# A change to a kernel

A Trainium2 kernel in raw Bass. Each change is traced through the code before it is run; then its result is given, and at the end why.

## The inputs

The reference program's inputs, by name, type and shape:

~~~text
x: float32 [2, 256, 128]
ctx_1024: float32 [2, 512, 128]
mask_BxS2_bk0: bool [2, 512]
L0_attn_Wq: float32 [128, 128]
L0_attn_Wk: float32 [128, 128]
L0_attn_Wv: float32 [128, 128]
L0_attn_Wp: float32 [128, 128]
L0_attn_bp: float32 [128]
L0_attn_conv_w: float32 [128, 3]
L0_attn_conv_b: float32 [128]
L0_xattn_Wq_c: float32 [128, 128]
L0_xattn_bq_c: float32 [128]
L0_xattn_Wk_s: float32 [128, 128]
L0_xattn_bk_s: float32 [128]
L0_xattn_Wv_s: float32 [128, 128]
L0_xattn_bv_s: float32 [128]
L0_xattn_Wq_s: float32 [128, 128]
L0_xattn_bq_s: float32 [128]
L0_xattn_Wk_c: float32 [128, 128]
L0_xattn_bk_c: float32 [128]
L0_xattn_Wv_c: float32 [128, 128]
L0_xattn_bv_c: float32 [128]
L0_xattn_Wg: float32 [128, 256]
L0_xattn_bg: float32 [128]
L0_ffn_gate_w: float32 [64, 128]
L0_ffn_gate_bias: float32 [64]
L0_ffn_eg_w: float32 [64, 64, 128]
L0_ffn_eu_w: float32 [64, 64, 128]
L0_ffn_ed_w: float32 [64, 128, 64]
L0_ffn_sg_w: float32 [128, 128]
L0_ffn_su_w: float32 [128, 128]
L0_ffn_sd_w: float32 [128, 128]
L1_attn_w_q: float32 [128, 16, 64]
L1_attn_w_k: float32 [128, 16, 64]
L1_attn_w_v: float32 [128, 16, 64]
L1_attn_w_o: float32 [128, 16, 64]
L1_xattn_Wq: float32 [128, 128]
L1_xattn_bq: float32 [128]
L1_xattn_Wk: float32 [128, 128]
L1_xattn_bk: float32 [128]
L1_xattn_Wv: float32 [128, 128]
L1_xattn_bv: float32 [128]
L1_xattn_Wo: float32 [128, 128]
L1_xattn_bo: float32 [128]
L1_ffn_router_w: float32 [8, 128]
L1_ffn_w_fc: float32 [8, 128, 512]
L1_ffn_b_fc: float32 [8, 512]
L1_ffn_w_proj: float32 [8, 512, 128]
L1_ffn_b_proj: float32 [8, 128]
~~~

## The kernel

This version passes the check below. Parts that the changes do not touch are left out, as marked.

~~~python
from contextlib import ExitStack
import numpy as np
import concourse.bass as bass
from concourse import mybir
F32 = mybir.dt.float32
F32R = mybir.dt.float32r
U8 = mybir.dt.uint8
ALU = mybir.AluOpType
ACT = mybir.ActivationFunctionType
AX = mybir.AxisListType.X
D = 128
NB = 2
S = 256
SC = 512
T = NB * S
C = NB * SC
TT = T // 128
HD = 8
NH = 16
E0, I0 = 64, 64
G0, TG0, K0 = 8, 4, 6
NP = E0 // 2
KQ = 64
HP = NH // 2
E1, H1, K1 = 8, 512, 2
HC = H1 // 128
NEG = -1.0e30
IDENT = [("ident", D)]
FRONT = [("xT", T), ("WkvT", 2 * D), ("WqT", D)]
LOCAL = [("conv", 4), ("blocks", D), ("heads", NH), ("x_tok", T), ("WpT", D)]
CROSS = [("ctxT", C), ("KsT_w", D), ("QsT_w", D), ("Vs_w", D), ("QcT_w", D), ("KcT_w", D), ("Vc_w", D),
         ("gate_w", 2 * D), ("cols", 5)]
ROUTE = [("gw", E0), ("reset8", TT * G0), ("reset64", TT * E0), ("rw", E1)]
HEADS = [("wo", NH * KQ), ("causal", 128), ("half", 2)]
MASKED = [("Kr_w", 4 * D), ("Qr_w", 4 * D), ("V_w", D), ("O_w", D), ("qb", 4), ("kb", 4), ("sel", 5)]
PACKS = {"ident": IDENT, "front": FRONT, "local": LOCAL, "cross": CROSS, "route": ROUTE, "heads": HEADS, "masked": MASKED}
ROWS = [("bp", D), ("bvs", D), ("bvc", D), ("gbias", E0), ("bv", D), ("bo", D)]
SEL_LO_Q, SEL_LO_K, SEL_MASK, SEL_MAX, SEL_MAXES = range(5)
REPS = 3
HROWS = 32
ROW_MAX, ROW_MASK = REPS * HD, REPS * HD + 1
VW = HD + 1
def width(pack):
    return sum(n for _, n in pack)
def build(nc, packs, rows, bproj, maskin, pairs_w, heads_w, up_w, down_w, out):
    with ExitStack() as ctx:
# ... lines 47 to 53 left out
        def sb(name, shape, dt=F32, stack=ctx):
            return stack.enter_context(nc.sbuf_tensor(name, shape, dt))
        def sem(name):
            return ctx.enter_context(nc.semaphore(name))
        psum = ctx.enter_context(nc.psum_tensor("psum", [128, 8, 512], F32))
        pk = {n: sb("pk_" + n, [128, width(p)]) for n, p in PACKS.items() if n not in ("front", "local", "cross")}
        rowb = sb("rowb", [128, width(ROWS)])
        bpj = sb("bpj", [E1, D])
        maskb = sb("maskb", [128, C], U8)
        x_tok = sb("x_tok", [128, TT, D])
        res = sb("res", [128, TT, D])
        stats = sb("stats", [128, TT, 6])
        mv = sb("mv", [128, TT, 2])
        vare = sb("vare", [128, TT])
        rstd = sb("rstd", [128, TT])
        mhalf = sb("minus_half", [128, TT])
        one1 = sb("one", [128, 1])
        unused = sb("table_load_output", [128, 1])
        xT = sb("xT_f32", [128, T])
        xh = sb("xh", [128, T], F32R)
        xl = sb("xl", [128, T], F32R)
        identr = sb("identr", [128, 128], F32R)
        causr = sb("causr", [128, 128], F32R)
        KX = sb("k4_packed", [128, 4, C], F32R)
# ... lines 78 to 105 left out
        def place(n):
            o = 0
            for name, w in PACKS[n]:
                at[name] = pk[n][:, o:o + w]
                o += w
# ... lines 111 to 116 left out
        ident = at["ident"]
# ... lines 118 to 121 left out
        s_rstd = sem("rstd_powed")
        s_xn = sem("x_tile_normed")
        s_xT = sem("x_transposed")
        s_xh = sem("x_hi")
        s_xl = sem("x_lo")
        s_out = sem("output_stored")
        s_dve = sem("dve_step")
        s_pool = sem("pool_step")
        s_mh = sem("minus_half_set")
        block = ctx.enter_context(nc.Block())
        count = {"dve": 0, "pool": 0}
        def dstep(dve, ins):
            count["dve"] += 1
            ins.then_inc(s_dve, 1)
            dve.wait_ge(s_dve, count["dve"])
        def pstep(pool, ins):
            count["pool"] += 1
            ins.then_inc(s_pool, 1)
            pool.wait_ge(s_pool, count["pool"])
        def tiles(ap, n=TT):
            return ap.rearrange("p (t d) -> p t d", t=n)
        Y = tiles(psum[:, 7, :])
        def norm_vector(dve, n, zz=Y):
            dve.wait_ge(s_y, n + 1)
            for i in range(TT):
                ins = dve.bn_stats(stats[:, i, :], zz[:, i, :])
            dstep(dve, ins)
            for i in range(TT):
                ins = dve.bn_aggr(mv[:, i, :], stats[:, i, :])
            dstep(dve, ins)
            dve.tensor_scalar(vare[:], mv[:, :, 1], 1e-5, None, ALU.add).then_inc(s_var, 1)
            dve.wait_ge(s_rstd, n + 1)
            for i in range(TT):
                dve.tensor_scalar(x_tok[:, i, :], zz[:, i, :], mv[:, i, 0:1], rstd[:, i:i + 1],
                                  ALU.subtract, ALU.mult).then_inc(s_xn, 1)
        def norm_pool(pool, n):
            pool.wait_ge(s_var, n + 1)
            if n == 0:
                pool.wait_ge(s_mh, 1)
            pool.tensor_tensor(rstd[:], vare[:], mhalf[:], ALU.pow).then_inc(s_rstd, 1)
        def norm_tensor(pe, n):
            for i in range(TT):
                pe.wait_ge(s_xn, n * TT + i + 1)
                ins = pe.transpose(psum[:, 6, i * 128:i * 128 + 128], x_tok[:, i, :], ident)
            ins.then_inc(s_xT, 1)
        def norm_scalar(act, n):
            act.wait_ge(s_xT, n + 1)
            act.activation(xT[:] if n == 0 else xh[:], psum[:, 6, :], ACT.Copy).then_inc(s_xh, 1)
        def load_table(act, func):
            act.activation(unused[:], one1[:], func)
        def norm_lo(dve, n):
            dve.wait_ge(s_xh, n + 1)
            dve.tensor_tensor(xl[:], psum[:, 6, :], xh[:].bitcast(F32), ALU.subtract).then_inc(s_xl, 1)
        def residual_first(pe, r):
            pe.matmul(psum[:, 7, :], ident, r.rearrange("p t d -> p (t d)"), start=True, stop=False,
                      skip_group_check=True)
        def three(pe, out_, wh, wl, ah, al, start=True, stop=True, skip=False):
            pe.matmul(out_, wh, ah, start=start, stop=False, skip_group_check=skip)
            pe.matmul(out_, wl, ah, start=False, stop=False, skip_group_check=skip)
            return pe.matmul(out_, wh, al, start=False, stop=stop, skip_group_check=skip)
        def three_early(pe, n, out_, wh, wl):
            pe.wait_ge(s_xh, n + 1)
            pe.matmul(out_, wh, xh[:], start=True, stop=False)
            pe.matmul(out_, wl, xh[:], start=False, stop=False)
            pe.wait_ge(s_xl, n)
            return pe.matmul(out_, wh, xl[:], start=False, stop=True)
        kmin = sb("kmin", [128, TT, D], stack=early)
        kphi = sb("kphi", [128, TT, D], stack=early)
        qmin = sb("qmin", [128, T], stack=early)
        qphi = sb("qphi", [128, T], stack=early)
        v_one = sb("v_one", [128, TT, D + 1], stack=early)
# ... lines 193 to 219 left out
        def context_kq(pe, k):
            w, h = (at["KsT_w"], at["QsT_w"])[k // 2], k % 2
            if k == 0:
                pe.wait_ge(s_in["cross"], 16)
            if k >= 2:
                pe.wait_ge(s_cev, k - 1)
            pe.matmul(psum[:, 4 + k % 2, :], w, at["ctxT"][:, h * 512:h * 512 + 512],
                      start=True, stop=True).then_inc(s_cps, 1)
        def stage0_tensor(pe):
            pe.wait_ge(s_in["front"], 16)
            for a in range(2):
# ... lines 231 to 233 left out
                ins.then_inc(s_kv, 1)
            pe.matmul(psum[:, 0, :], at["WqT"], at["xT"], start=True, stop=True).then_inc(s_q, 1)
            pe.wait_ge(s_phi, 1)
            pe.wait_ge(s_v, 1)
# ... lines 238 to 276 left out
        def mask_rows(dve):
            sel = at["sel"]
            dve.wait_ge(s_in["mask"], 16)
            dve.wait_ge(s_in["masked"], 16)
            dstep(dve, dve.tensor_scalar(km[:], maskb[:], -NEG, NEG, ALU.mult, ALU.add))
            dve.tensor_scalar(kones[:], km[:], sel[:, SEL_MASK:SEL_MASK + 1], sel[:, SEL_MAXES:SEL_MAXES + 1],
                              ALU.mult, ALU.add).then_inc(s_mk, 1)
        def stage0_vector(dve):
            dve.wait_ge(s_kv, 1)
            dve.tensor_scalar(kmin[:], tiles(psum[:, 1, :]), 0.0, None, ALU.min).then_inc(s_km, 1)
            dve.wait_ge(s_ke, 1)
            dve.scalar_tensor_tensor(kphi[:], tiles(psum[:, 1, :]), 0.0, kmin[:], ALU.max, ALU.add).then_inc(s_phi, 1)
            dve.wait_ge(s_q, 1)
            dve.tensor_scalar(qmin[:], psum[:, 0, :], 0.0, None, ALU.min).then_inc(s_km, 1)
            dve.wait_ge(s_ke, 2)
            dve.scalar_tensor_tensor(qphi[:], psum[:, 0, :], 0.0, qmin[:], ALU.max, ALU.add).then_inc(s_phi, 1)
# ... lines 293 to 337 left out
        def stage0_pool(pool):
# ... lines 339 to 341 left out
            pool.wait_ge(s_in["ident"], 16)
            pool.tensor_tensor(identr[:], ident, one1[:].broadcast_to([128, 128]), ALU.mult).then_inc(s_ir, 1)
            pool.wait_ge(s_in["local"], 16)
            pool.wait_ge(s_in["rows"], 16)
            pool.tensor_tensor(res[:], tiles(at["x_tok"]),
                               at["bp"].rearrange("p (o d) -> p o d", o=1).broadcast_to([128, TT, D]),
                               ALU.add).then_inc(s_res, 1)
# ... lines 349 to 369 left out
        def k4_tensor(pe, n, bank):
            if n >= 6:
                pe.wait_ge(s_k4a, n - 1)
            c = slice(n % 2 * 512, n % 2 * 512 + 512)
            pe.matmul(psum[:, bank, :], at["Kr_w"][:, n // 2 * D:n // 2 * D + D], at["ctxT"][:, c],
                      start=True, stop=False)
            pe.matmul(psum[:, bank, :], identr[:], kones[:, c], start=False, stop=True).then_inc(s_k4, 1)
        def k4_scalar(act, n, bank):
            act.wait_ge(s_k4, n + 1)
            if n >= 4:
                act.wait_ge(s_k4d, n - 3)
            bias = at["kb"][:, n // 2:n // 2 + 1]
            act.activation(kxf[:, n % 4, :], psum[:, bank, :], ACT.Identity, bias=bias)
            act.activation(kxr[:, n % 4, :], psum[:, bank, :], ACT.Identity, bias=bias).then_inc(s_k4a, 1)
        def k4_pool(pool, n, part):
            if part == 0:
                pool.wait_ge(s_k4a, n + 1)
                pstep(pool, pool.tensor_tensor(
                    kxr[:, n % 4, :].bitcast(F32), kxr[:, n % 4, :].bitcast(F32),
                    at["sel"][:, SEL_LO_K:SEL_LO_K + 1].broadcast_to([128, 512]), ALU.mult))
            else:
                pool.tensor_tensor(KX[:, n // 2, n % 2 * 512:n % 2 * 512 + 512], kxr[:, n % 4, :].bitcast(F32),
                                   kxf[:, n % 4, :], ALU.add).then_inc(s_k4d, 1)
        def v4_tensor(pe):
            for i in range(C // 128):
                ins = pe.matmul(psum[:, (4, 6)[i // 4], i % 4 * 128:i % 4 * 128 + 128],
                                at["ctxT"][:, i * 128:i * 128 + 128], at["V_w"], start=True, stop=True)
                if i % 4 == 3:
                    ins.then_inc(s_v4, 1)
        def v4_scalar(act):
            for a in range(2):
                act.wait_ge(s_v4, a + 1)
                act.activation(vf[:, 4 * a:4 * a + 4, :, :],
                               psum[:, (4, 6)[a], :].rearrange("p (t h d) -> p t h d", t=4, h=NH),
                               ACT.Copy).then_inc(s_v4a, 1)
        def v4_pool(pool):
            pool.wait_ge(s_v4a, 2)
            pool.tensor_tensor(Vx[:, :, :, 0:HD], vf,
                               at["bv"].rearrange("p (o h d) -> p o h d", o=1, h=NH).broadcast_to([128, 8, NH, HD]),
                               ALU.add).then_inc(s_vp, 1)
# ... lines 410 to 443 left out
        s_o2c = sem("context_attended_copied")
        s_g = sem("gate_summed")
        s_gt = sem("gate_tanh")
        s_mix = sem("gated")
        s_hbg = sem("half_gate_bias")
        BK2 = [0, 1, 7, 2]
        def s2_at(k):
            return psum[:, BK2[k // 2], k % 2 * S:k % 2 * S + S]
        def stage1_tensor(pe):
            pe.wait_ge(s_xh, 1)
            pe.matmul(psum[:, 0, :], at["QcT_w"], xT[:], start=True, stop=True).then_inc(s_p1, 1)
            pe.matmul(psum[:, 1, :], at["KcT_w"], xT[:], start=True, stop=True).then_inc(s_p1, 1)
            pe.wait_ge(s_p1c, 1)
            pe.wait_ge(s_cev, 4)
            pe.wait_ge(s_cvd, 1)
            for i in range(TT):
                pe.matmul(psum[:, 3 + i, :], QcT[:, i * 128:i * 128 + 128], KsT[:, i // 2 * SC:i // 2 * SC + SC],
                          start=True, stop=True).then_inc(s_s1, 1)
            for i in range(TT):
# ... lines 463 to 515 left out
        def stage1_scalar(act):
            for k, dst in enumerate((QcT, KcT)):
                act.wait_ge(s_p1, k + 1)
                act.activation(dst[:], psum[:, k, :], ACT.Identity,
                               bias=at["cols"][:, 2 + k:3 + k]).then_inc(s_p1c, 1)
            for i in range(TT):
                act.wait_ge(s_m1, i + 1)
# ... lines 523 to 528 left out
            for b in range(NB):
                act.wait_ge(s_t1, b + 1)
                act.activation(P1T[:, b, :, :].rearrange("p (a j) s -> p a (j s)", a=2),
                               psum[:, 3 + 2 * b:5 + 2 * b, :], ACT.Copy).then_inc(s_t1c, 1)
            stage2_early_scalar(act)
            act.wait_ge(s_o1, 1)
            act.activation(c2s[:], psum[:, 3, :], ACT.Copy).then_inc(s_o1c, 1)
            act.wait_ge(s_o2, 1)
            act.activation(s2c[:], psum[:, 4, :], ACT.Copy).then_inc(s_o2c, 1)
            act.wait_ge(s_g, 1)
            act.wait_ge(s_hbg, 1)
            act.activation(gth[:], psum[:, 6, :], ACT.Tanh, bias=hbg[:, 0:1], scale=0.5).then_inc(s_gt, 1)
            for n in range(2, 4):
                k4_scalar(act, n, n - 2)
            norm_scalar(act, 1)
        def stage1_vector(dve):
            dve.tensor_scalar(hbg[:], at["cols"][:, 4:5], 0.5, None, ALU.mult).then_inc(s_hbg, 1)
            for i in range(TT):
                dve.wait_ge(s_s1, i + 1)
                dstep(dve, dve.tensor_reduce(mx1[:, i:i + 1], psum[:, 3 + i, :], AX, ALU.max))
                dve.tensor_scalar(mx1[:, i:i + 1], mx1[:, i:i + 1], -SCALE1, None, ALU.mult).then_inc(s_m1, 1)
            dve.wait_ge(s_p1, 3)
            dve.tensor_tensor(Vc[:], tiles(psum[:, 2, :]),
                              at["bvc"].rearrange("p (o d) -> p o d", o=1).broadcast_to([128, TT, D]),
                              ALU.add).then_inc(s_p1v, 1)
            for k in range(4):
                dve.wait_ge(s_s2, k + 1)
                m = mx2[:, 2 * k:2 * k + 2]
                dstep(dve, dve.tensor_reduce(m, psum[:, BK2[k], :].rearrange("p (a s) -> p a s", a=2), AX, ALU.max))
                dve.tensor_scalar(m, m, -SCALE1, None, ALU.mult).then_inc(s_m2, 1)
            dve.wait_ge(s_e1, TT)
            dstep(dve, dve.reciprocal(sm1[:], sm1[:]))
            for i in range(TT):
                dve.tensor_scalar(P1[:, i, :], P1[:, i, :], sm1[:, i:i + 1], None, ALU.mult).then_inc(s_n1, 1)
            dve.wait_ge(s_e2, 8)
            dstep(dve, dve.reciprocal(sm2[:], sm2[:]))
# ... lines 565 to 581 left out
        def stage1_pool(pool):
            constants_pool(pool)
            norm_pool(pool, 1)
# ... lines 585 to 614 left out
        LOOPS = (NP - 4) // 4
        def bc(ap, n):
            return ap.rearrange("p (a o) -> p a o", o=1).broadcast_to([128, ap.shape[1], n])
# ... lines 618 to 633 left out
        def normalised(dve, v, chosen, n, eps, done):
            c_ = comb[:].rearrange("p t e -> p (t e)")[:, 0:TT * n].rearrange("p (t e) -> p t e", t=TT)
            dstep(dve, dve.tensor_tensor(c_, v, chosen, ALU.mult))
            dstep(dve, dve.tensor_reduce(wsum[:], c_, AX, ALU.add))
            if eps:
                dstep(dve, dve.tensor_scalar(wsum[:], wsum[:], eps, None, ALU.add))
            dstep(dve, dve.reciprocal(wsum[:], wsum[:]))
            dve.tensor_tensor(c_, c_, bc(wsum[:], n), ALU.mult).then_inc(done, 1)
        def load_pair(sp, p, slot):
            sp.dma_start(raw[:, slot, :], pairs_w[p + 1, :, :]).then_inc(s_gu[slot], 16)
        def stage2_sync(sp):
            for p in range(-1, 3):
                load_pair(sp, p, p % 4)
            with sp.Fori(0, LOOPS) as it:
                for j in range(4):
                    sp.wait_ge(s_wlo, it * 4 + j + 1)
                    load_pair(sp, it * 4 + j + 3, (j + 3) % 4)
            sp.wait_ge(s_wlo, NP - 3)
            load_pair(sp, NP - 1, (NP - 1) % 4)
        def constants_pool(pool):
            pool.wait_ge(s_in["route"], 16)
            pstep(pool, pool.tensor_copy(gwh[:], at["gw"]))
            pool.tensor_tensor(gwl[:], at["gw"], gwh[:].bitcast(F32), ALU.subtract)
            pstep(pool, pool.tensor_copy(rwh[:], at["rw"]))
            pool.tensor_tensor(rwl[:], at["rw"], rwh[:].bitcast(F32), ALU.subtract)
            pool.wait_ge(s_in["heads"], 16)
            pool.tensor_copy(causr[:], at["causal"]).then_inc(s_const, 1)
        def pair_lo(pool, p, slot):
            pool.wait_ge(s_whi, p + 2)
            pool.tensor_tensor(wlo[:, slot, :], raw[:, slot, 0:384], whi[:, slot, 0:384].bitcast(F32),
                               ALU.subtract).then_inc(s_wlo, 1)
# ... lines 665 to 685 left out
        def pair_h_hi(act, p, par):
            act.wait_ge(s_h, p + 2)
            act.activation(hhi[:, par, :], hh[:, par, :], ACT.Copy).then_inc(s_hhi, 1)
        def pair_hi(act, slot, turn):
            act.wait_ge(s_gu[slot], turn * 16 + 16)
            act.activation(whi[:, slot, :], raw[:, slot, :], ACT.Copy).then_inc(s_whi, 1)
        def pair_silu(act, p, par):
            act.wait_ge(s_pg, p + 2)
            act.wait_ge(s_h1, p)
            act.activation(sg[:, par, :], psum[:, par, :], ACT.Silu).then_inc(s_silu, 1)
        def stage2_early_scalar(act):
            for p in range(-1, 2):
                pair_hi(act, p % 4, 0)
        def stage2_scalar(act):
            act.wait_ge(s_lg, 1)
            act.activation(score[:], psum[:, 5, 0:TT * E0].rearrange("p (t e) -> p t e", t=TT), ACT.Tanh,
                           scale=0.5).then_inc(s_th, 1)
            act.wait_ge(s_pg, 1)
            act.activation(sg[:, 1, :], psum[:, 1, :], ACT.Silu).then_inc(s_silu, 1)
# ... lines 705 to 709 left out
            act.wait_ge(s_cT, 1)
            act.activation(combT[:], psum[:, 6, :], ACT.Copy).then_inc(s_combT, 1)
            pair_h_hi(act, -1, 1)
            with act.Fori(0, LOOPS) as it:
# ... lines 714 to 725 left out
            act.wait_ge(s_d, NP + 1)
            act.activation(moeT[:], psum[:, 6, :], ACT.Copy).then_inc(s_mT, 1)
            norm_scalar(act, 2)
        def pair_h1(dve, p, par):
            dve.wait_ge(s_silu, p + 2)
            dve.wait_ge(s_pu, p + 2)
            dve.tensor_tensor(h1[:, par, :], psum[:, 2 + par, :], sg[:, par, :], ALU.mult).then_inc(s_h1, 1)
        def pair_h(dve, p, par):
            dve.wait_ge(s_pc, p + 1)
            dve.wait_ge(s_h1, p + 2)
            if not isinstance(p, int) or p > 0:
                dve.wait_ge(s_hhi, p)
            dve.tensor_tensor(hh[:, par, :], psum[:, 4 + par, :], h1[:, par, :], ALU.mult).then_inc(s_h, 1)
        def pair_h_lo(dve, p, par):
            dve.wait_ge(s_hhi, p + 2)
            dve.tensor_tensor(hlo[:, par, :], hh[:, par, :], hhi[:, par, :].bitcast(F32), ALU.subtract).then_inc(s_hlo, 1)
        def stage2_vector(dve):
            dve.wait_ge(s_th, 1)
# ... lines 744 to 755 left out
            dstep(dve, dve.tensor_copy(combhl[:, :, 0:E0].bitcast(F32R), comb[:]))
            dve.tensor_tensor(combhl[:, :, E0:2 * E0], comb[:], combhl[:, :, 0:E0], ALU.subtract).then_inc(s_comb, 1)
            pair_h1(dve, -1, 1)
            dve.wait_ge(s_h1, 1)
# ... lines 760 to 775 left out
        def pair_gate_up(pe, p, slot, par):
            pe.wait_ge(s_wlo, p + 2)
            if not isinstance(p, int) or p > 0:
                pe.wait_ge(s_h1, p)
            three(pe, psum[:, par, :], whi[:, slot, 0:128], wlo[:, slot, 0:128], xh[:], xl[:]).then_inc(s_pg, 1)
            three(pe, psum[:, 2 + par, :], whi[:, slot, 128:256], wlo[:, slot, 128:256], xh[:], xl[:]).then_inc(s_pu, 1)
        def pair_spread(pe, p, slot, par):
            if not isinstance(p, int) or p > 1:
                pe.wait_ge(s_h, p)
            pe.matmul(psum[:, 4 + par, :], whi[:, slot, 384:512], combT[:], start=True, stop=True).then_inc(s_pc, 1)
        def pair_down(pe, p, slot, par, first=False, last=False):
            pe.wait_ge(s_hlo, p + 2)
            three(pe, psum[:, 6, :], whi[:, slot, 256:384], wlo[:, slot, 256:384], hhi[:, par, :], hlo[:, par, :],
                  start=first, stop=last, skip=True).then_inc(s_d, 1)
        def stage2_tensor(pe):
            pe.wait_ge(s_xh, 2)
            pe.wait_ge(s_const, 1)
            for i in range(TT):
                t, o_ = slice(i * 128, i * 128 + 128), psum[:, 5, i * E0:i * E0 + E0]
                pe.matmul(o_, xh[:, t], gwh[:], start=True, stop=False)
                pe.matmul(o_, xh[:, t], gwl[:], start=False, stop=False)
                pe.wait_ge(s_xl, 1)
                ins = pe.matmul(o_, xl[:, t], gwh[:], start=False, stop=True)
            ins.then_inc(s_lg, 1)
            pair_gate_up(pe, -1, 3, 1)
            pair_gate_up(pe, 0, 0, 0)
            v4_tensor(pe)
            pe.wait_ge(s_v4a, 1)
            k4_tensor(pe, 4, 4)
            pe.wait_ge(s_v4a, 2)
            k4_tensor(pe, 5, 6)
            k4_tensor(pe, 6, 4)
            k4_tensor(pe, 7, 6)
            residual_first(pe, x_tok[:])
            pe.wait_ge(s_k4a, 8)
            pe.wait_ge(s_comb, 1)
            for i in range(TT):
                ins = pe.transpose(psum[:, 6, i * 128:i * 128 + 128], combhl[:, i, :], ident)
            ins.then_inc(s_cT, 1)
            pair_gate_up(pe, 1, 1, 1)
            pe.wait_ge(s_combT, 1)
            pair_spread(pe, 0, 0, 0)
            pair_down(pe, -1, 3, 1, first=True)
            pair_spread(pe, 1, 1, 1)
            with pe.Fori(0, LOOPS) as it:
                for j in range(4):
                    pair_gate_up(pe, it * 4 + j + 2, (j + 2) % 4, j % 2)
                    pair_down(pe, it * 4 + j, j, j % 2)
                    pair_spread(pe, it * 4 + j + 2, (j + 2) % 4, j % 2)
            for p in range(NP - 4, NP):
                if p + 2 < NP:
                    pair_gate_up(pe, p + 2, (p + 2) % 4, p % 2)
                pair_down(pe, p, p % 4, p % 2, last=p == NP - 1)
                if p + 2 < NP:
                    pair_spread(pe, p + 2, (p + 2) % 4, p % 2)
            pe.wait_ge(s_mT, 1)
            for i in range(TT):
                ins = pe.matmul(Y[:, i, :], moeT[:, i * 128:i * 128 + 128], ident, start=False, stop=True,
                                skip_group_check=True)
            ins.then_inc(s_y, 1)
            norm_tensor(pe, 2)
        UN = 2 * HP
# ... lines 838 to 840 left out
        QS = sb("q_heads_scaled", [128, HP, T], stack=late)
        KS = sb("k_heads", [128, HP, T], stack=late)
        VS = sb("v_heads", [128, TT, HP, 128], stack=late)
        PP = sb("probs", [128, 3, 2, 384], stack=late)
        PT = sb("probs_T", [128, 2, 2, 384], stack=late)
# ... lines 846 to 865 left out
        heads_o = at["wo"].rearrange("p (n w) -> p n w", n=HP)
        FIRST = [j for p in range(4) for j in (("q", p), ("k", p))] + [("v", i) for i in range(TT)]
        FIRST += [j for p in range(4, HP) for j in (("q", p), ("k", p))]
        PROJ = FIRST + [("v", TT + i) for i in range(TT)]
        PBANK = [j % 6 for j in range(len(FIRST))] + [4, 5, 6, 4]
        by_act = [kind == "q" or (kind == "v" and n in (0, 2)) for kind, n in PROJ]
        def copied(j):
            return (s_ja, sum(by_act[:j + 1])) if by_act[j] else (s_jd, j + 1 - sum(by_act[:j + 1]))
        def stage3_sync(sp):
            sp.wait_ge(s_xn, 2 * TT)
            sp.wait_ge(s_k4d, 8)
            for p in range(HP):
                sp.dma_start(wsr[:, p, :], heads_w[p, :, :]).then_inc(s_wsr[p], 16)
        def head_split(pool, p):
            pool.wait_ge(s_wsr[p], 16)
            pstep(pool, pool.tensor_copy(wsh[:, p, :], wsr[:, p, :]))
            pool.tensor_tensor(wsl[:, p, :], wsr[:, p, :], wsh[:, p, :].bitcast(F32), ALU.subtract).then_inc(s_ws, 1)
        def head_norm(pool, u):
            w = u % 3
            pool.wait_ge(s_rs, u + 1)
            pool.tensor_tensor(PP[:, w, :, 0:256], PP[:, w, :, 0:256], bc(rsum[:, u % 2, 0:2], 256), ALU.mult)
            pool.tensor_tensor(PP[:, w, :, 256:384], PP[:, w, :, 256:384], bc(rsum[:, u % 2, 2:4], 128),
                               ALU.mult).then_inc(s_nr, 1)
        def stage3_early_pool(pool):
            for p in range(5):
                head_split(pool, p)
        def stage3_pool(pool):
            for p in range(5, HP):
                head_split(pool, p)
            for u in range(UN):
                head_norm(pool, u)
                if u == 4:
                    q4_weights_hi(pool)
                if u == 6:
                    q4_weights_lo(pool)
                if u == 8:
                    pool.memset(mxt[:], 0.0).then_inc(s_mz, 1)
            norm_pool(pool, 3)
        def head_project(pe, j):
# ... lines 905 to 910 left out
            if kind == "v":
                t, h = slice(n % TT * 128, n % TT * 128 + 128), n // TT * 4
                pe.wait_ge(s_ws, h + 4)
                if PBANK[j] == 6:
                    pe.wait_ge(s_xl, 2)
                wh, wl = wsh[:, h:h + 4, 256:384], wsl[:, h:h + 4, 256:384]
                pe.matmul(o_, xh[:, t], wh, start=True, stop=False)
                pe.matmul(o_, xh[:, t], wl, start=False, stop=False)
                pe.matmul(o_, xl[:, t], wh, start=False, stop=True).then_inc(s_jp, 1)
            else:
                w = slice(0, 128) if kind == "q" else slice(128, 256)
# ... lines 922 to 924 left out
                else:
                    three(pe, o_, wsh[:, n, w], wsl[:, n, w], xh[:], xl[:]).then_inc(s_jp, 1)
        def head_scores(pe, u):
            p, b, k = u // 2, u % 2, u % 2 * 2
# ... lines 929 to 976 left out
        def head_output(pe, u):
            p, b = u // 2, u % 2
            pe.wait_ge(s_ot, u + 1)
            for i in range(2):
                ins = pe.matmul(Y[:, 2 * b + i, :], OTs[:, u % 2, i * 128:i * 128 + 128], heads_o[:, p, :],
                                start=False, stop=p == HP - 1, skip_group_check=True)
            ins.then_inc(s_op if u < UN - 1 else s_y, 1)
        def stage3_tensor(pe):
            for j in range(len(FIRST)):
# ... lines 986 to 1016 left out
        def stage3_scalar(act):
            load_table(act, ACT.Exp)
            for j, (kind, n) in enumerate(PROJ):
                if by_act[j]:
                    act.wait_ge(s_jp, j + 1)
                    if kind == "q":
                        act.activation(QS[:, n, :], psum[:, PBANK[j], :], ACT.Copy, scale=SCALE3).then_inc(s_ja, 1)
                    else:
                        act.activation(VS[:, n % TT, n // TT * 4:n // TT * 4 + 4, :],
                                       psum[:, PBANK[j], :].rearrange("p (a d) -> p a d", a=4),
                                       ACT.Copy).then_inc(s_ja, 1)
            for u in range(UN):
                head_exps(act, u)
            norm_scalar(act, 3)
        def head_copy(dve, j):
            kind, n = PROJ[j]
            dve.wait_ge(s_jp, j + 1)
            if kind == "k":
                dve.tensor_copy(KS[:, n, :], psum[:, PBANK[j], :]).then_inc(s_jd, 1)
            else:
                dve.tensor_copy(VS[:, n % TT, n // TT * 4:n // TT * 4 + 4, :],
                                psum[:, PBANK[j], :].rearrange("p (a d) -> p a d", a=4)).then_inc(s_jd, 1)
        def head_max(dve, u):
            k = u % 2 * 2
            dve.wait_ge(s_S, u + 1)
            if u >= 2:
                dve.wait_ge(s_ex, u - 1)
            dve.tensor_reduce(nmx[:, u % 2, 0:2], psum[:, k:k + 2, 0:256], AX, ALU.max, negate=True)
            dve.tensor_reduce(nmx[:, u % 2, 2:4], psum[:, k:k + 2, 256:384], AX, ALU.max, negate=True).then_inc(s_mx, 1)
        def head_inverse(dve, u):
            dve.wait_ge(s_ex, u + 1)
            if u >= 2:
                dve.wait_ge(s_nr, u - 1)
            dve.reciprocal(rsum[:, u % 2, :], sums[:, u % 2, :]).then_inc(s_rs, 1)
        def head_turn_copy(dve, u):
            dve.wait_ge(s_pt, u + 1)
            if u >= 2:
                dve.wait_ge(s_pv, u - 1)
            dve.tensor_copy(PT[:, u % 2, :, :], psum[:, 4:6, 0:384]).then_inc(s_ptc, 1)
        def head_out_copy(dve, u):
            dve.wait_ge(s_pv, u + 1)
            if u >= 2:
                dve.wait_ge(s_op, u - 1)
            dve.tensor_copy(OTs[:, u % 2, :], psum[:, 6, 0:256]).then_inc(s_ot, 1)
# ... lines 1061 to 1081 left out
        STEPS = 2 * 4
        QBANK = (7, 4, 5, 6)
        KBANK = (4, 5, 7)
# ... lines 1085 to 1098 left out
        s_xo = sem("attended4_normed")
        s_x4t = sem("attended4_turned")
        s_x4c = sem("attended4_turned_copied")
        O4 = tiles(psum[:, 2, :]).rearrange("p t (h w) -> p t h w", h=4)
        def q4_weights_hi(pool):
            pstep(pool, pool.tensor_copy(Qrh[:], at["Qr_w"]))
        def q4_weights_lo(pool):
            pool.tensor_tensor(Qrl[:], at["Qr_w"], Qrh[:].bitcast(F32), ALU.subtract).then_inc(s_qw, 1)
        def stage4_pool(pool):
            pool.wait_ge(s_xn, 4 * TT)
            pool.tensor_tensor(res[:], x_tok[:],
                               at["bo"].rearrange("p (o d) -> p o d", o=1).broadcast_to([128, TT, D]),
                               ALU.add).then_inc(s_res, 1)
            norm_pool(pool, 4)
        def q4_project(pe, t):
            w = slice(t * D, t * D + D)
            three(pe, psum[:, QBANK[t], :], Qrh[:, w], Qrl[:, w], xh[:], xl[:]).then_inc(s_qp, 1)
        def q4_scores(pe, m):
            t, b, i, pair = m // 8, m // 4 % 2, m // 2 % 2, 1 - m % 2
# ... lines 1118 to 1149 left out
        def q4_turn(pe, s):
            pe.wait_ge(s_xm, min(4 * s + 5, 4 * STEPS) if s else 4)
            for i in range(2):
                ins = pe.transpose(psum[:, 0 if s else 7, i * 128:i * 128 + 128], mxt[:, s % 2, i, :], ident)
            ins.then_inc(s_xt, 1)
# ... lines 1155 to 1184 left out
        def v4_turn(pe, t):
            pe.wait_ge(s_xc, t + 1)
            pe.wait_ge(s_xm, min(8 * t + 18, 4 * STEPS))
            if t:
                pe.wait_ge(s_xo, t)
            for i in range(TT):
                ins = pe.transpose(psum[:, 2, i * 128:i * 128 + 128], OS[:, i * 128:i * 128 + 128], ident)
            ins.then_inc(s_xr, 1)
# ... lines 1193 to 1234 left out
        def stage4_scalar(act):
            act.wait_ge(s_in["masked"], 16)
            def q_copy(t):
                act.wait_ge(s_qp, t + 1)
                b = at["qb"][:, t:t + 1]
                act.activation(xq[t], psum[:, QBANK[t], :], ACT.Identity, bias=b)
                act.activation(rq[:, t, :], psum[:, QBANK[t], :], ACT.Identity, bias=b).then_inc(s_qe, 1)
            def o_copy(t):
                act.wait_ge(s_xp, 4 * t + 4)
                act.activation(OS[:], psum[:, 6, :], ACT.Copy).then_inc(s_xc, 1)
            for t in range(4):
                q_copy(t)
            for n in range(8 * STEPS):
                act.wait_ge(s_ST, n + 1)
                if n >= PS4:
                    act.wait_ge(s_xp, (n - PS4) // 4 + 1)
                act.activation(P4[:, n % PS4, :], psum[:, KBANK[n % 3], :], ACT.Exp, scale=SCALE4).then_inc(s_xe, 1)
                if n % 16 == 3 and n > 16:
                    o_copy(n // 16 - 1)
            o_copy(3)
            act.wait_ge(s_x4t, 1)
            act.activation(aT4[:], psum[:, 0, :], ACT.Copy).then_inc(s_x4c, 1)
            norm_scalar(act, 4)
        def stage4_vector(dve):
            dve.wait_ge(s_mz, 1)
            def q_split(t):
                dve.wait_ge(s_qe, t + 1)
                dve.scalar_tensor_tensor(Yq[:, t, :], rq[:, t, :].bitcast(F32), at["sel"][:, SEL_LO_Q:SEL_LO_Q + 1],
                                         xq[t], ALU.mult, ALU.add).then_inc(s_qy, 1)
            def maxima(m):
                s, i, pair = m // 4, m // 2 % 2, 1 - m % 2
                dve.wait_ge(s_xs, m + 1)
                if s >= 2 and m % 4 == 0:
                    dve.wait_ge(s_xt, s - 1)
                rows = mxt[:, s % 2, i, :].rearrange("p (h r) -> p h r", h=4)
                dve.tensor_reduce(rows[:, 2 * pair:2 * pair + 2, ROW_MAX], psum[:, 2 * (m % 2):2 * (m % 2) + 2, :], AX,
                                  ALU.max).then_inc(s_xm, 1)
            def put_max(s):
                dve.wait_ge(s_xt, s + 1)
                if s == 0:
                    dve.wait_ge(s_qy, 1)
                t, q = s // 2, slice(s % 2 * S, s % 2 * S + S)
                dve.scalar_tensor_tensor(Qx[:, t, q], psum[:, 0 if s else 7, 0:S], at["sel"][:, SEL_MAX:SEL_MAX + 1],
                                         Yq[:, t, q].bitcast(F32), ALU.mult, ALU.add).then_inc(s_xq, 1)
            def norm_heads(t):
                dve.wait_ge(s_xr, t + 1)
                dstep(dve, dve.reciprocal(rs4[:], O4[:, :, :, HD]))
                dve.tensor_tensor(att4[:, :, t * 32:t * 32 + 32].rearrange("p t (h d) -> p t h d", h=4),
                                  O4[:, :, :, 0:HD],
                                  rs4[:].rearrange("p t (h o) -> p t h o", o=1).broadcast_to([128, TT, 4, HD]),
                                  ALU.mult).then_inc(s_xo, 1)
# ... lines 1286 to 1311 left out
        OS = sb("attended4_T_raw", [128, T], stack=late6)
# ... lines 1313 to 1321 left out
        acc = sb("experts_summed", [128, TT, D], stack=late5)
# ... lines 1323 to 1336 left out
        s_fc = sem("expert_hidden_chunk_summed")
        s_ge = sem("expert_hidden_chunk_gelu")
        s_pj = sem("expert_output")
        s_ac = sem("expert_added")
        def load_up(sp, e, slot):
            sp.dma_start(upr[:, slot, :], up_w[e, :, :]).then_inc(s_up[slot], 16)
        def load_down(sp, e, slot):
            sp.dma_start(dnr[:, slot, :], down_w[e, :, :]).then_inc(s_dn[slot], 16)
        def stage5_sync(sp):
            sp.wait_ge(s_xn, 4 * TT)
            for e in range(2):
                load_up(sp, e, e)
                load_down(sp, e, e)
            with sp.Fori(0, E1 // 2 - 1) as it:
                for j in range(2):
                    sp.wait_ge(s_fb, it * 2 + j + 1)
                    load_up(sp, it * 2 + j + 2, j)
                    sp.wait_ge(s_pj, it * 2 + j + 1)
                    load_down(sp, it * 2 + j + 2, j)
        def expert_split(pool, e, par, turn):
            pool.wait_ge(s_up[par], turn * 16 + 16)
            pool.tensor_tensor(fch[:, par, :], upr[:, par, 0:H1], one1[:].broadcast_to([128, H1]),
                               ALU.mult).then_inc(s_fh, 1)
            pool.wait_ge(s_fh, e + 1)
            pool.tensor_tensor(fcl[:, par, :], upr[:, par, 0:H1], fch[:, par, :].bitcast(F32),
                               ALU.subtract).then_inc(s_fl, 1)
            pool.tensor_tensor(fcb[:, par, :], upr[:, par, H1:H1 + HC], one1[:].broadcast_to([128, HC]),
                               ALU.mult).then_inc(s_fb, 1)
        def stage5_pool(pool):
            expert_split(pool, 0, 0, 0)
            expert_split(pool, 1, 1, 0)
            with pool.Fori(0, E1 // 2 - 1) as it:
                for j in range(2):
                    pool.wait_ge(s_ge, it * 8 + j * 4 + 4)
                    expert_split(pool, it * 2 + j + 2, j, it + 1)
            norm_pool(pool, 5)
        def expert_up(pe, e, par, first=False):
            pe.wait_ge(s_fl, e + 1)
            for c in range(HC):
                if not first:
                    pe.wait_ge(s_ge, (e - 1) * 4 + c + 1)
                w = slice(c * 128, c * 128 + 128)
                three(pe, psum[:, c, :], fch[:, par, w], fcl[:, par, w], xh[:], xl[:]).then_inc(s_fc, 1)
        def expert_down(pe, e, par, turn):
            pe.wait_ge(s_dn[par], turn * 16 + 16)
            pe.wait_ge(s_ge, e * 4 + 4)
            pe.wait_ge(s_ac, e if isinstance(e, int) else e + 1)
            for i in range(TT):
                for c in range(HC):
                    ins = pe.matmul(psum[:, 4 + par, i * 128:i * 128 + 128], hT[:, par, c, i * 128:i * 128 + 128],
                                    dnr[:, par, c * D:c * D + D], start=c == 0, stop=c == HC - 1)
            ins.then_inc(s_pj, 1)
        def stage5_tensor(pe):
            pe.wait_ge(s_xh, 5)
            pe.wait_ge(s_xl, 4)
            for i in range(TT):
                t = slice(i * 128, i * 128 + 128)
                ins = three(pe, psum[:, 5, i * E1:i * E1 + E1], xh[:, t], xl[:, t], rwh[:], rwl[:])
            ins.then_inc(s_l5, 1)
            expert_up(pe, 0, 0, first=True)
            with pe.Fori(0, E1 // 2 - 1) as it:
                for j in range(2):
                    expert_up(pe, it * 2 + j + 1, 1 - j)
                    expert_down(pe, it * 2 + j, j, it)
            pe.wait_ge(s_c5, 1)
            for i in range(TT):
                ins = pe.transpose(psum[0:E1, 6, i * 128:i * 128 + 128], comb5[:, i, :], ident)
            ins.then_inc(s_c5t, 1)
            expert_up(pe, E1 - 1, 1)
            expert_down(pe, E1 - 2, 0, E1 // 2 - 1)
            pe.wait_ge(s_c5c, 1)
            pe.wait_ge(s_in["bproj"], 16)
            for i in range(TT):
                ins = pe.matmul(Y[:, i, :], cT5[:, i * 128:i * 128 + 128], bpj[:], start=True, stop=True)
            ins.then_inc(s_y, 1)
            expert_down(pe, E1 - 1, 1, E1 // 2 - 1)
        def expert_gelu(act, e, par):
            act.wait_ge(s_fb, e + 1)
            for c in range(HC):
                act.wait_ge(s_fc, e * 4 + c + 1)
                act.activation(hT[:, par, c, :], psum[:, c, :], ACT.Gelu_apprx_tanh,
                               bias=fcb[:, par, c:c + 1]).then_inc(s_ge, 1)
        def stage5_scalar(act):
            act.wait_ge(s_d5, 1)
            act.activation(p5[:], p5[:], ACT.Exp).then_inc(s_e5, 1)
            load_table(act, ACT.Gelu_apprx_tanh)
            expert_gelu(act, 0, 0)
            with act.Fori(0, E1 // 2 - 1) as it:
                for j in range(2):
                    expert_gelu(act, it * 2 + j + 1, 1 - j)
            act.wait_ge(s_c5t, 1)
            act.activation(cT5[:], psum[0:E1, 6, :], ACT.Copy).then_inc(s_c5c, 1)
            expert_gelu(act, E1 - 1, 1)
        def expert_add(dve, e, par):
            dve.wait_ge(s_ac, e + 1)
            dve.wait_ge(s_pj, e + 1)
            for i in range(TT):
                ins = dve.scalar_tensor_tensor(acc[:, i, :], psum[:, 4 + par, i * 128:i * 128 + 128],
                                               comb5e[:, i, e, :], acc[:, i, :], ALU.mult, ALU.add)
            ins.then_inc(s_ac, 1)
        comb5 = comb[:].rearrange("p t e -> p (t e)")[:, 0:TT * E1].rearrange("p (t e) -> p t e", t=TT)
        comb5e = comb[:].rearrange("p t e -> p (t e)")[:, 0:TT * E1].rearrange("p (t e o) -> p t e o", t=TT, o=1)
        def stage5_vector(dve):
            lg = psum[:, 5, 0:TT * E1].rearrange("p (t e) -> p t e", t=TT)
            dve.wait_ge(s_l5, 1)
            dstep(dve, dve.tensor_reduce(mx5[:], lg, AX, ALU.max))
            dve.tensor_tensor(p5[:], lg, bc(mx5[:], E1), ALU.subtract).then_inc(s_d5, 1)
            dve.tensor_copy(acc[:], x_tok[:]).then_inc(s_ac, 1)
            dve.wait_ge(s_e5, 1)
            dstep(dve, dve.tensor_reduce(mx5[:], p5[:], AX, ALU.add))
# ... lines 1447 to 1465 left out
        def _(sp):
            for n in ("front", "ident", "local"):
                sp.dma_start(pk[n][:], packs[n]).then_inc(s_in[n], 16)
            sp.dma_start(rowb[:], rows.broadcast_to([128, width(ROWS)])).then_inc(s_in["rows"], 16)
            sp.dma_start(maskb[:], maskin.broadcast_to([128, C])).then_inc(s_in["mask"], 16)
            sp.dma_start(bpj[:], bproj).then_inc(s_in["bproj"], 16)
            for n in ("cross", "masked", "route", "heads"):
                sp.dma_start(pk[n][:], packs[n]).then_inc(s_in[n], 16)
            stage2_sync(sp)
            stage3_sync(sp)
            stage5_sync(sp)
            for i in range(0, TT, 2):
                sp.wait_ge(s_xn, (6 - 1) * TT + i + 2)
                sp.dma_start(out[:, i:i + 2, :], x_tok[:, i:i + 2, :]).then_inc(s_out, 16)
            sp.wait_ge(s_out, 32)
        @block.tensor
        def _(pe):
            stage0_tensor(pe)
            stage1_tensor(pe)
            stage2_tensor(pe)
            stage3_tensor(pe)
            stage4_tensor(pe)
            stage5_tensor(pe)
        @block.vector
        def _(dve):
            stage0_vector(dve)
            stage1_vector(dve)
            stage2_vector(dve)
            stage3_vector(dve)
            stage4_vector(dve)
            stage5_vector(dve)
        @block.scalar
        def _(act):
            stage0_scalar(act)
            stage1_scalar(act)
            stage2_scalar(act)
            stage3_scalar(act)
            stage4_scalar(act)
            stage5_scalar(act)
        @block.gpsimd
        def _(pool):
            stage0_pool(pool)
            stage1_pool(pool)
            stage2_pool(pool)
            stage3_pool(pool)
            stage4_pool(pool)
            stage5_pool(pool)
def kernel(**inputs):
# ... lines 1514 to 1517 left out
    def col(v):
        return v.reshape(-1, 1)
    def tok(v):
        return v.reshape(-1, 128, v.shape[-1]).transpose(1, 0, 2).reshape(128, -1)
# ... lines 1522 to 1533 left out
    def packed_heads(w):
        w4 = np.zeros((4, 4, HROWS // HD, HD, w.shape[-1]), f)
        w4[:, :, :REPS] = w.reshape(4, 4, 1, HD, -1)
        return w4.reshape(4, 128, -1)
    def packed_w(w):
        return packed_heads(w).transpose(2, 0, 1).reshape(128, -1)
    def packed_b(b):
        return packed_heads(b.reshape(D, 1))[:, :, 0].T
# ... lines 1542 to 1581 left out
    aps = {n: nc.dram_tensor(n, a.shape, mybir.dt.from_np(a.dtype), kind="ExternalInput").ap()
           for n, a in arrays.items()}
    out = nc.dram_tensor("out", (T, D), F32, kind="ExternalOutput").ap()
# ... lines 1585 to 1590 left out
~~~

## The check

Each version is built for the chip and then run in the instruction-level simulator with its race detector on. The run must end, and the outputs must be finite and agree with the reference within bounds. A version can fail by a data race, a semaphore race, a deadlock, NaN or inf, wrong values, a read of memory that it has not written, or a refusal by the build. The simulator fills memory that was never written with NaN and refuses most reads of bytes that still belong to an earlier tile. The race detector takes semaphore waits and drains, with what follows from them, as order. Queue order serves between TensorE's matmuls and transposes, except in the row-tile case below; on another engine it does not order a compute instruction's write after an earlier compute instruction's read, whatever the distance. It also counts as data races, when nothing orders them, two engines on one PSUM bank and 32-partition quadrant, reads included; two matmuls from different row tiles of one tiling mode into one bank and quadrant; and two Pool instructions in which different Q7 cores both read or both write the same 16 partitions, the cores being counted from each operand's start partition. A wait on an engine's compute instruction covers its earlier compute instructions. Most reads of SBUF or PSUM bytes last written under another tensor's name are refused, padding included.

## Change 1, to the kernel above

~~~diff
--- before.py
+++ after.py
@@ -128,6 +128,8 @@
         s_dve = sem("dve_step")
         s_pool = sem("pool_step")
         s_mh = sem("minus_half_set")
+        s_nm = sem("x_less_mean")
+        s_xa = sem("x_tile_normed_act")
         block = ctx.enter_context(nc.Block())
         count = {"dve": 0, "pool": 0}
         def dstep(dve, ins):
@@ -141,6 +143,7 @@
         def tiles(ap, n=TT):
             return ap.rearrange("p (t d) -> p t d", t=n)
         Y = tiles(psum[:, 7, :])
+        XB = (0, 2, 5, 0, 0)
         def norm_vector(dve, n, zz=Y):
             dve.wait_ge(s_y, n + 1)
             for i in range(TT):
@@ -150,8 +153,11 @@
                 ins = dve.bn_aggr(mv[:, i, :], stats[:, i, :])
             dstep(dve, ins)
             dve.tensor_scalar(vare[:], mv[:, :, 1], 1e-5, None, ALU.add).then_inc(s_var, 1)
+            for i in (1, 3):
+                ins = dve.tensor_scalar(x_tok[:, i, :], zz[:, i, :], mv[:, i, 0:1], None, ALU.subtract)
+            ins.then_inc(s_nm, 1)
             dve.wait_ge(s_rstd, n + 1)
-            for i in range(TT):
+            for i in (0, 2):
                 dve.tensor_scalar(x_tok[:, i, :], zz[:, i, :], mv[:, i, 0:1], rstd[:, i:i + 1],
                                   ALU.subtract, ALU.mult).then_inc(s_xn, 1)
         def norm_pool(pool, n):
@@ -161,17 +167,29 @@
             pool.tensor_tensor(rstd[:], vare[:], mhalf[:], ALU.pow).then_inc(s_rstd, 1)
         def norm_tensor(pe, n):
             for i in range(TT):
-                pe.wait_ge(s_xn, n * TT + i + 1)
-                ins = pe.transpose(psum[:, 6, i * 128:i * 128 + 128], x_tok[:, i, :], ident)
-            ins.then_inc(s_xT, 1)
+                pe.wait_ge(s_xa if i % 2 else s_xn, n * 2 + i // 2 + 1)
+                ins = pe.transpose(psum[:, (6, XB[n])[i // 2], i * 128:i * 128 + 128], x_tok[:, i, :], ident)
+                if i % 2:
+                    ins.then_inc(s_xT, 1)
+        def norm_tiles(act, n):
+            act.wait_ge(s_nm, n + 1)
+            act.wait_ge(s_rstd, n + 1)
+            for i in (1, 3):
+                act.activation(x_tok[:, i, :], x_tok[:, i, :], ACT.Copy, scale=rstd[:, i:i + 1]).then_inc(s_xa, 1)
         def norm_scalar(act, n):
-            act.wait_ge(s_xT, n + 1)
-            act.activation(xT[:] if n == 0 else xh[:], psum[:, 6, :], ACT.Copy).then_inc(s_xh, 1)
+            norm_tiles(act, n)
+            for h in range(2):
+                act.wait_ge(s_xT, 2 * n + h + 1)
+                c = slice(h * 256, h * 256 + 256)
+                act.activation(xT[:, c] if n == 0 else xh[:, c], psum[:, (6, XB[n])[h], c], ACT.Copy).then_inc(s_xh, 1)
         def load_table(act, func):
             act.activation(unused[:], one1[:], func)
         def norm_lo(dve, n):
-            dve.wait_ge(s_xh, n + 1)
-            dve.tensor_tensor(xl[:], psum[:, 6, :], xh[:].bitcast(F32), ALU.subtract).then_inc(s_xl, 1)
+            for h in range(2):
+                dve.wait_ge(s_xh, 2 * n + h + 1)
+                c = slice(h * 256, h * 256 + 256)
+                ins = dve.tensor_tensor(xl[:, c], psum[:, (6, XB[n])[h], c], xh[:, c].bitcast(F32), ALU.subtract)
+            ins.then_inc(s_xl, 1)
         def residual_first(pe, r):
             pe.matmul(psum[:, 7, :], ident, r.rearrange("p t d -> p (t d)"), start=True, stop=False,
                       skip_group_check=True)
@@ -180,7 +198,7 @@
             pe.matmul(out_, wl, ah, start=False, stop=False, skip_group_check=skip)
             return pe.matmul(out_, wh, al, start=False, stop=stop, skip_group_check=skip)
         def three_early(pe, n, out_, wh, wl):
-            pe.wait_ge(s_xh, n + 1)
+            pe.wait_ge(s_xh, 2 * n + 2)
             pe.matmul(out_, wh, xh[:], start=True, stop=False)
             pe.matmul(out_, wl, xh[:], start=False, stop=False)
             pe.wait_ge(s_xl, n)
@@ -450,7 +468,7 @@
         def s2_at(k):
             return psum[:, BK2[k // 2], k % 2 * S:k % 2 * S + S]
         def stage1_tensor(pe):
-            pe.wait_ge(s_xh, 1)
+            pe.wait_ge(s_xh, 2)
             pe.matmul(psum[:, 0, :], at["QcT_w"], xT[:], start=True, stop=True).then_inc(s_p1, 1)
             pe.matmul(psum[:, 1, :], at["KcT_w"], xT[:], start=True, stop=True).then_inc(s_p1, 1)
             pe.wait_ge(s_p1c, 1)
@@ -788,7 +806,7 @@
             three(pe, psum[:, 6, :], whi[:, slot, 256:384], wlo[:, slot, 256:384], hhi[:, par, :], hlo[:, par, :],
                   start=first, stop=last, skip=True).then_inc(s_d, 1)
         def stage2_tensor(pe):
-            pe.wait_ge(s_xh, 2)
+            pe.wait_ge(s_xh, 4)
             pe.wait_ge(s_const, 1)
             for i in range(TT):
                 t, o_ = slice(i * 128, i * 128 + 128), psum[:, 5, i * E0:i * E0 + E0]
@@ -872,7 +890,8 @@
         def copied(j):
             return (s_ja, sum(by_act[:j + 1])) if by_act[j] else (s_jd, j + 1 - sum(by_act[:j + 1]))
         def stage3_sync(sp):
-            sp.wait_ge(s_xn, 2 * TT)
+            sp.wait_ge(s_xn, 2 * 2)
+            sp.wait_ge(s_xa, 2 * 2)
             sp.wait_ge(s_k4d, 8)
             for p in range(HP):
                 sp.dma_start(wsr[:, p, :], heads_w[p, :, :]).then_inc(s_wsr[p], 16)
@@ -1105,7 +1124,8 @@
         def q4_weights_lo(pool):
             pool.tensor_tensor(Qrl[:], at["Qr_w"], Qrh[:].bitcast(F32), ALU.subtract).then_inc(s_qw, 1)
         def stage4_pool(pool):
-            pool.wait_ge(s_xn, 4 * TT)
+            pool.wait_ge(s_xn, 4 * 2)
+            pool.wait_ge(s_xa, 4 * 2)
             pool.tensor_tensor(res[:], x_tok[:],
                                at["bo"].rearrange("p (o d) -> p o d", o=1).broadcast_to([128, TT, D]),
                                ALU.add).then_inc(s_res, 1)
@@ -1343,7 +1363,8 @@
         def load_down(sp, e, slot):
             sp.dma_start(dnr[:, slot, :], down_w[e, :, :]).then_inc(s_dn[slot], 16)
         def stage5_sync(sp):
-            sp.wait_ge(s_xn, 4 * TT)
+            sp.wait_ge(s_xn, 4 * 2)
+            sp.wait_ge(s_xa, 4 * 2)
             for e in range(2):
                 load_up(sp, e, e)
                 load_down(sp, e, e)
@@ -1387,7 +1408,7 @@
                                     dnr[:, par, c * D:c * D + D], start=c == 0, stop=c == HC - 1)
             ins.then_inc(s_pj, 1)
         def stage5_tensor(pe):
-            pe.wait_ge(s_xh, 5)
+            pe.wait_ge(s_xh, 10)
             pe.wait_ge(s_xl, 4)
             for i in range(TT):
                 t = slice(i * 128, i * 128 + 128)
@@ -1427,6 +1448,7 @@
             act.wait_ge(s_c5t, 1)
             act.activation(cT5[:], psum[0:E1, 6, :], ACT.Copy).then_inc(s_c5c, 1)
             expert_gelu(act, E1 - 1, 1)
+            norm_tiles(act, 5)
         def expert_add(dve, e, par):
             dve.wait_ge(s_ac, e + 1)
             dve.wait_ge(s_pj, e + 1)
@@ -1475,7 +1497,8 @@
             stage3_sync(sp)
             stage5_sync(sp)
             for i in range(0, TT, 2):
-                sp.wait_ge(s_xn, (6 - 1) * TT + i + 2)
+                sp.wait_ge(s_xn, (6 - 1) * 2 + i // 2 + 1)
+                sp.wait_ge(s_xa, (6 - 1) * 2 + i // 2 + 1)
                 sp.dma_start(out[:, i:i + 2, :], x_tok[:, i:i + 2, :]).then_inc(s_out, 16)
             sp.wait_ge(s_out, 32)
         @block.tensor
~~~

### Trace

1. Hunks in order.
- New semaphores `s_nm`, `s_xa`.
- `XB = (0, 2, 5, 0, 0)`: PSUM bank for tiles 2 and 3 of norms 0 to 4.
- `norm_vector`: Vector subtracts the mean of tiles 1, 3 into `x_tok` before `s_rstd`, then finishes tiles 0, 2.
- `norm_tensor`: tiles alternate `s_xn`/`s_xa`; banks 6 and `XB[n]`; `s_xT` twice.
- `norm_tiles` (new): Scalar multiplies tiles 1, 3 by `rstd` in place. `norm_scalar`: calls it, then two half copies, `s_xh` twice.
- `norm_lo`: two halves, one `s_xl`.
- `three_early`, `stage1_tensor`, `stage2_tensor`, `stage5_tensor`: `s_xh` values doubled.
- `stage3_sync`, `stage4_pool`, `stage5_sync`, output: `s_xn` rescaled, `s_xa` added.
- `stage5_scalar`: `norm_tiles(act, 5)` at the end.

2. Counts. Each norm adds 2 to `s_xn`, 2 to `s_xa`, 1 to `s_nm`. For n=0 the transposes wait s_xn>=1, s_xa>=1, s_xn>=2, s_xa>=2; for n=2, 5, 5, 6, 6; for n=4, 9, 9, 10, 10. Only norms 0 to 4 transpose, so `s_xT` and `s_xh` end at 10. `norm_lo(n)` waits 2n+1 and 2n+2. `stage1_tensor` wants 2 (n=0 complete), `stage2_tensor` 4 (n=1), `stage5_tensor` 10 (n=4). `three_early` wants 2n+2. `s_xl` still gains one per call, and `stage5_tensor` still waits 4, which means no call for n=0. The output waits 11 and 12 on both semaphores, reached by norm 5. `stage3_sync` wants 4 and 4 (norms 0, 1); `stage4_pool` and `stage5_sync` 8 and 8 (norms 0 to 3). Each semaphore has one incrementing engine, so no wait can be met by a mixture of increments.

3. Vector's own order. `mv` is complete through `dstep(dve, ins)` before the subtraction. `s_nm` rides on tile 3; a wait on it covers tile 1. Scalar waits `s_nm` and `s_rstd` before reading `x_tok` and `rstd`, so both operands are written and visible. The in-place activation has identical input and output patterns. Numerically the same difference is multiplied by the same `rstd`, rounded to fp32 between as on Vector.

4. Legality. The Trainium skill page on ScalarE's activation LUTs gives scale and bias as immediates or `[128,1]` per-partition pointers; `rstd[:, i:i + 1]` is such an fp32 operand, with no bias supplied. Vector's `tensor_scalar` with a pointer scalar and `None` matches `P1[:, i, :], sm1[:, i:i + 1], None`. Its tensor input is one PSUM or SBUF operand. Half slices start at column 256, inside one bank.

5. Does the early write to `x_tok` tiles 1, 3 overrun an old reader, since it no longer sits behind `s_rstd`? Tensor's readers are its transposes and `residual_first(pe, x_tok[:])`; these precede the `s_y` increment that `dve.wait_ge(s_y, n + 1)` waits on. The delicate reader is Pool's `res[:] = x_tok + bo` in `stage4_pool`: formerly `s_rstd` for n=4 covered it, as `norm_pool(pool, 4)` follows it. Now only `s_y` >= 5 stands before the write. `res` is the attended output's residual with `.then_inc(s_res, 1)`; a Tensor read of it before the norm-4 `s_y` gives the order. The consuming lines of `stage4_tensor` are left out, so the wait itself is not visible; nothing printed shows the read unordered.

6. Vector's read of `x_tok` in `dve.tensor_copy(acc[:], x_tok[:])` includes tiles written by Scalar in norm 4. `dve.wait_ge(s_l5, 1)` precedes it; Tensor reached that increment after s_xa>=10. The write in norm 5 comes after `dve.wait_ge(s_ac, e + 1)`, which covers that copy. Both directions are ordered.

7. `rstd` is now read by Scalar too. Pool rewrites it after `s_var` of the next norm, which follows `s_y`, which Tensor reaches after the `s_xa` waits. The last norm has no rewrite. `mv` is rewritten behind the same `s_y`; its readers on Vector end in `s_nm` or `s_xn`, which feed Tensor's waits.

8. Bank 6 against `XB[n]`. Tensor finishes tiles 0 and 1 in bank 6, then increments `s_xT`; Scalar reads bank 6 while Tensor fills the other bank. Vector reads bank 6 after s_xh 2n+1 while Scalar reads `XB[n]`, and `XB[n]` only after 2n+2. No two engines share a bank and quadrant at once. The PSUM page of the Trainium skill makes even read against read a collision; the half order avoids it.

9. Bank 0, n=0. Tile 2's transpose overwrites bank 0 after `s_xn` and `s_xa` waits, which cover prior Vector readers. `stage1_tensor` next writes bank 0 with `QcT_w` after s_xh>=2, when Scalar's second copy is finished. Closed.

10. Bank 2, n=1. Earlier use is `BK2[3]` and the `Vc` projection. Vector consumed the scores, and waited `dve.wait_ge(s_e2, 8)` for Scalar's exponentials. The next writer is `pair_gate_up(pe, 0, 0, 0)` at `psum[:, 2 + par, :]`, after the logits loop's `pe.wait_ge(s_xl, 1)`. That covers both halves of `norm_lo(1)`, since the increment is on the second. `v4_tensor` into bank 6 comes later still.

11. Bank 5, n=2. Last use was `pair_spread` for p=31, par 1, read by Vector in `pair_h`, ahead of `s_xn`. In stage 3 `PBANK` is j % 6, so bank 5 is first job 5. Job 0 on bank 0 must consume `xl`, and `three_early` with n=2 waits s_xl>=2 before doing so; jobs follow in Tensor's order. The choice of job for `three_early` is in left-out lines, but the printed `three(...)` also reads `xl`, so job 5 follows an `xl` consumer.

12. Bank 0, n=3 and n=4. Head scores in bank 0 are consumed before the final `s_y`. In stage 4 `QBANK` holds 7, 4, 5, 6; bank 0 is next written by `q4_scores`, whose operands follow `q4_project` and its `xl`. For n=4, `aT4` is copied from bank 0 by Scalar before `norm_tiles`. `stage5_tensor` waits s_xl>=4 before `expert_up` writes banks 0 to 3.

13. Is there a new cycle, since Tensor's transposes need Scalar to have reached `norm_scalar`? In `stage1_scalar`, `k4_scalar` for n=2, 3 precedes `norm_scalar(act, 1)` and needs `s_k4`. If Tensor issued those two after `norm_tensor(1)`, it would hang. That place in `stage1_tensor` is left out; stage 2's printed calls begin at 4, so 2 and 3 are in stage 1. For n=2 the order is `s_mT`, `s_y`, then transposes: `moeT` precedes `norm_scalar(act, 2)`, no cycle. n=3 and n=4 have all Scalar work upstream of `s_y`. `norm_tiles(act, 5)` follows the last gelu, and no gelu waits on it.

14. `xl` and `xh` overwrites by half: Scalar's first half waits `s_xT`, later in Tensor's queue than every earlier matmul reading them; Vector's first half waits for Scalar's copy. Closed.

15. Forecast: no fault follows from the printed lines. The riskiest access is the second-half transpose bank, closed by the `s_xl` waits before each next writer. Remaining doubt lies in unseen order around `norm_tensor(0)` and `norm_tensor(1)`, in the unseen `s_res` wait, and in any unseen `s_xn` or `s_xh` wait.

Verdict before the run: it passes the check (chance of passing: 82 in 100).

### Result

The version passed the check. It also gave the right result on a Trainium2 chip.

## Why change 1 passed

A near version failed with a data race:

~~~text
PsumBankConflict: PSUM bank conflict (core 0): Activation READ(psum) and the earlier DVE READ(psum) both use PSUM bank 7, partitions 0-31, and nothing orders them: the earlier instruction is DVE instruction #28 and engine Activation is only synchronized with DVE instructions through #26.
[cut]
~~~

From that version to this one (the hunks that bear on the fault; 6 others are left out):

~~~diff
--- before.py
+++ after.py
@@ -154,6 +154,8 @@
             dstep(dve, ins)
             dve.tensor_scalar(vare[:], mv[:, :, 1], 1e-5, None, ALU.add).then_inc(s_var, 1)
+            for i in (1, 3):
+                ins = dve.tensor_scalar(x_tok[:, i, :], zz[:, i, :], mv[:, i, 0:1], None, ALU.subtract)
+            ins.then_inc(s_nm, 1)
             dve.wait_ge(s_rstd, n + 1)
-            dve.scalar_tensor_tensor(nmr[:], mv[:, :, 0], -1.0, rstd[:], ALU.mult, ALU.mult).then_inc(s_nm, 1)
             for i in (0, 2):
                 dve.tensor_scalar(x_tok[:, i, :], zz[:, i, :], mv[:, i, 0:1], rstd[:, i:i + 1],
@@ -167,12 +169,12 @@
             for i in range(TT):
                 pe.wait_ge(s_xa if i % 2 else s_xn, n * 2 + i // 2 + 1)
-                ins = pe.transpose(psum[:, 6, i * 128:i * 128 + 128], x_tok[:, i, :], ident)
+                ins = pe.transpose(psum[:, (6, XB[n])[i // 2], i * 128:i * 128 + 128], x_tok[:, i, :], ident)
                 if i % 2:
                     ins.then_inc(s_xT, 1)
-        def norm_tiles(act, n, zz=Y):
+        def norm_tiles(act, n):
             act.wait_ge(s_nm, n + 1)
+            act.wait_ge(s_rstd, n + 1)
             for i in (1, 3):
-                act.activation(x_tok[:, i, :], zz[:, i, :], ACT.Identity, bias=nmr[:, i:i + 1],
-                               scale=rstd[:, i:i + 1]).then_inc(s_xa, 1)
+                act.activation(x_tok[:, i, :], x_tok[:, i, :], ACT.Copy, scale=rstd[:, i:i + 1]).then_inc(s_xa, 1)
         def norm_scalar(act, n):
             norm_tiles(act, n)
~~~

The easiest break is PSUM bank 7 (`Y`), which Vector keeps reading after `s_nm`, when it makes tiles 0 and 2 from `zz[:, i, :]`. Scalar now works at the same time on tiles 1 and 3, and what keeps it out of the bank is `act.activation(x_tok[:, i, :], x_tok[:, i, :], ACT.Copy, scale=rstd[:, i:i + 1])`, whose tensor input is SBUF. Vector has subtracted the means of both tiles before `ins.then_inc(s_nm, 1)`, and Scalar waits on `s_nm` and `s_rstd`.

In the near version Scalar read `zz[:, i, :]` itself after `s_nm`, which sat on the `nmr` instruction, ahead of Vector's loop over tiles 0 and 2. The message has Activation synchronized with DVE only through #26, while DVE #28 also reads bank 7. Likely #26 is the `nmr` instruction and #28 one of the two tile instructions. The check and the PSUM page of the Trainium skill both count read against read on one bank and quadrant as a conflict, whatever the columns. The page measured that pairing as an error on trn2; no chip run of the near version itself is shown.

The near version also kept both transpose halves in bank 6, where Tensor could write the second while Scalar copied the first, if its copies went by halves as they do here; those lines are not printed. The message shown does not report it; `XB` separates them.

The trace in hindsight. The forecast was right. No access that the trace cleared proved at fault, but one sentence of step 15 is too wide: `s_xl` waits do not stand before each next writer, since for n=0 it is `pe.wait_ge(s_xh, 2)` that closes bank 0, as step 9 says. Step 8 closes the split of bank 6 and `XB[n]`, and step 3 has Scalar read `x_tok`. No step says that this read keeps Scalar out of bank 7 while Vector still reads it, the conflict the near version met; step 15 ranks the transpose bank as riskiest instead.

Step 5 (the `s_res` wait), step 11 (which job uses `three_early`), step 12 (`q4_scores`) and step 13 (the place of `k4_tensor` 2 and 3) rested partly on left-out lines. In step 11, that `three(...)` reads `xl` is no wait in itself. The pass settles those doubts for the checker, and the unseen `s_xn` and `s_xh` waits too.

To carry over. When per-tile work on one PSUM bank is split between Vector and Scalar, check that only one of them touches the bank in the overlap, even if both only read and the columns differ. Note which instruction carries the semaphore and which later ones still read the bank.
